# A change to a kernel

A Trainium2 kernel in raw Bass. Each change is traced through the code before it is run; then its result is given, and at the end why.

## The inputs

The reference program's inputs, by name, type and shape:

~~~text
L0_attn_x: float32 [8, 1024, 128]
L0_attn_A_log: float32 [128, 16]
L0_attn_D_param: float32 [128]
L0_attn_Wd: float32 [128, 128]
L0_attn_bd: float32 [128]
L0_attn_WB: float32 [128, 16]
L0_attn_bB: float32 [16]
L0_attn_WC: float32 [128, 16]
L0_attn_bC: float32 [16]
L0_attn_Wr: float32 [128, 4]
L0_attn_br: float32 [4]
L0_attn_up_w: float32 [4, 128, 512]
L0_attn_up_b: float32 [4, 512]
L0_attn_down_w: float32 [4, 512, 128]
L0_attn_down_b: float32 [4, 128]
L0_attn_ln_w: float32 [128]
L0_attn_ln_b: float32 [128]
L0_ffn_w_gate: int32 [384, 128]
L0_ffn_w_up: int32 [384, 128]
L0_ffn_w_down: int32 [128, 384]
~~~

## The kernel

This version passes the check below. Parts that the changes do not touch are left out, as marked.

~~~python
from contextlib import ExitStack
import numpy as np
import concourse.bass as bass
from concourse import mybir
F32 = mybir.dt.float32
# ... lines 6 to 11 stand in the diff
NB, L, D = 8, 1024, 128
S = 16
E, F = 4, 512
NF = F // 128
H = 384
NH = H // 128
HALF = 512
NJ = HALF // 128
EPS = 1e-5
INV127 = 1.0 / 127.0
CLIP_B, CLIP_H = 2.0, 100.0
# ... lines 23 to 89 stand in the diff
        before, count = 0, None
        per = {"P": 0, "B": 0, "C": 0}
        for t in PE_STEPS:
            n = sum(x == bank for x in banks_of(t[2:]))
            per[t[1]] += n
            if t[1:] == (stage, *task):
                count = before + k + 1
            if self.runs[t[1]]:
# ... lines 98 to 104 stand in the diff
        def sb(name, shape, dt=F32):
            return ctx.enter_context(nc.sbuf_tensor(name, shape, dt))
        def pb(name, shape, dt=F32):
            return ctx.enter_context(nc.psum_tensor(name, shape, dt))
        def sem(name):
# ... lines 110 to 117 stand in the diff
        a_sb = sb("a_sb", [D, S])
        a_max = sb("a_max", [D, 1])
# ... lines 120 to 126 stand in the diff
        lnb_sb = sb("lnb_sb", [128, D])
        ident_wr = sb("ident_wr", [128, DE])
        ident = ident_wr[:, 0:D]
# ... lines 130 to 136 stand in the diff
        xT_sb = sb("xT_sb", [D, L])
        zb = sb("zb", [D, L])
# ... lines 139 to 153 left out
        delta = sb("delta", [D, L])
        dx = sb("dx", [D, L])
        x_again = sb("x_again", [D, L])
        decay = sb("decay", [D, NDECAY, L])
        inp = sb("inp", [D, L])
        state = sb("state", [D, L])
        prod = sb("prod", [D, NPROD, L])
# ... lines 161 to 174 stand in the diff
        x1h = sb("x1h", [D, HALF], F32R)
        x1l = sb("x1l", [D, HALF], F32R)
        hh = sb("hh", [128, NH, HALF])
        x2 = sb("x2", [128, 2, NJ, D])
# ... lines 179 to 181 left out
        rstd = sb("rstd", [128, 2, NJ])
# ... lines 183 to 188 stand in the diff
        filled = {n: sem(f"filled_{n}") for n in bank}
# ... lines 190 to 196 stand in the diff
        consts_ready = sem("consts_ready")
# ... lines 198 to 200 left out
        out_done = [sem(f"out_done{c}") for c in range(2)]
# ... lines 202 to 207 left out
        x_scaled = sem("x_scaled")
# ... lines 209 to 220 left out
        slow_steps = sem("slow_steps")
# ... lines 222 to 227 stand in the diff
        rstd_steps = sem("rstd_steps")
        normed = [sem(f"normed{c}") for c in range(2)]
# ... lines 230 to 241 stand in the diff
        def half(t, c):
            return t[:, c * HALF:(c + 1) * HALF]
        def by_token(n):
            return bank[n][:, :].rearrange("p (j d) -> p j d", j=NJ)
        block = ctx.enter_context(nc.Block())
        @block.sync
        def _(sp_):
            sp_.dma_start(xT_sb[:, :], xT[0]).then_inc(xT_in, 16)
            for dst, src in (
                (wd_sb[:, :], wd), (wbc_sb[:, :], wbc), (ident, ident_c), (bd_sb[:, :], bd), (bbc_sb[:, :], bbc),
# ... lines 252 to 277 stand in the diff
                    sp_.dma_start(xT_sb[:, :], xT[b]).then_inc(xT_in, 16)
                if it.runs["A"]:
                    b = it.b["A"]
# ... lines 281 to 301 stand in the diff
            def scan_operand(it, s, which):
                b = it.b["A"]
                ps, ready, used = (psB, b_ready, state_ready) if which == 0 else (psC, c_ready, prod_ready)
                wait(pe, used, S * b + s)
# ... lines 306 to 310 left out
            def fill(it, name, stage, task, k=0):
                wait(pe, drained[name], it.fills(name, stage, task, k) - 1)
            def run(it, stage, name, *args):
# ... lines 314 to 344 left out
                if name == "y_turn":
                    wait(pe, added, S * (b + 1))
                    for n, (j0, j1) in enumerate(Y_GROUPS):
                        t = banks[n]
                        fill(it, t, stage, task, n // 2)
                        for j in range(j0, j1):
# ... lines 351 to 377 stand in the diff
                    wait(pe, normed[c], 3 * b + 2)
                    fill(it, "T", stage, task)
                    for j in range(NJ):
                        mm = pe.transpose(bank["T"][:, j * 128:(j + 1) * 128], x1[:, c, j, :], ident)
# ... lines 382 to 388 stand in the diff
                        fill(it, u, stage, task, n // 2)
                        pe.matmul(bank[u][:, :], w[:, m * 128:(m + 1) * 128], x1h[:, :], start=True, stop=False)
                        pe.matmul(bank[u][:, :], w[:, m * 128:(m + 1) * 128], x1l[:, :], start=False, stop=True
                                  ).then_inc(filled[u], 1)
# ... lines 393 to 422 left out
        def _(act):
# ... lines 424 to 428 left out
            def run(it, stage, name, *args):
# ... lines 430 to 470 left out
                if name == "decay":
                    for s in range(*args):
                        if s == 0:
                            act.wait_ge(delta_next, b + 1)
                        wait(act, state_ready, S * b + s - NDECAY + 1)
# ... lines 476 to 498 stand in the diff
                    nc.scalar.activation(x1h[:, :], bank["T"][:, :], ACT.Copy).then_inc(x_high[c], 1)
                if name == "norm":
                    c, n = args
                    src, dst = ((moe, moe), (attn, x1), (x2, x2))[n]
                    act.wait_ge(rstd_ready[c], 3 * b + n + 1)
                    for j in range(NJ):
# ... lines 505 to 510 stand in the diff
                        u, nth = f"U{m % 2}", m // 2
                        act.wait_ge(filled[u], it.fills(u, stage, ("ff_up", c), nth))
                        nc.scalar.activation(hh[:, m, :], bank[u][:, :], ACT.Silu, scale=INV127
                                             ).then_inc(drained[u], 1)
# ... lines 515 to 522 left out
        def _(dve):
            v = nc.vector
            steps = [0]
            def setup(ins):
# ... lines 527 to 533 stand in the diff
            setup(v.memset(limits[:, 0:2], SAFE_B))
            setup(v.memset(limits[:, 2:3], SAFE_H))
            dve.wait_ge(first_in, 16 * FIRST)
# ... lines 537 to 540 left out
            setup(v.tensor_reduce(a_max[:, :], a_sb[:, :], X, ALU.max))
# ... lines 542 to 563 stand in the diff
                dve.wait_ge(x_again_in, 16 * (b + 1))
                v.tensor_tensor(inp[:, :], delta[:, :], psB[:, :], ALU.mult).then_inc(slow_steps, 1)
# ... lines 566 to 587 left out
            def run(it, stage, name, *args):
# ... lines 589 to 591 left out
                    v.tensor_reduce(bmax[:, :], bank["T"][:, 0:64 * NJ].rearrange("p (j s) -> p j s", s=32)[:, :, 0:S],
                                    X, ALU.max, apply_absolute_value=True).then_inc(drained["T"], 1)
# ... lines 594 to 607 left out
                    v.tensor_tensor_reduce(half(bnd, c), half(next_delta, c), bank["T"][:, :], 1.0, 0.0,
                                           ALU.mult, ALU.max, peak[:, c:c + 1]).then_inc(drained["T"], 1)
                if name == "majorant":
# ... lines 611 to 619 left out
                    v.tensor_tensor(over[:, :], peak[:, :], limits[:, :], ALU.is_gt).then_inc(flag_steps, 1)
                if name == "flag":
                    dve.wait_ge(filled["T"], it.fills("T", "P", ("flag",)))
                    v.tensor_reduce(clip_flag[:, :], bank["T"][0:1, 0:3], X, ALU.max).then_inc(drained["T"], 1)
# ... lines 624 to 668 stand in the diff
                        src = attn
                    else:
                        dve.wait_ge(filled["D"], it.fills("D", stage, ("ff_down", c)))
                        wait(dve, out_done[c], 16 * b)
                        v.scalar_tensor_tensor(out=x2[:, c, :, :].rearrange("p j d -> p (j d)"), in0=bank["D"][:, :],
                                               scalar=INV127, in1=x1[:, c, :, :].rearrange("p j d -> p (j d)"),
                                               op0=ALU.mult, op1=ALU.add).then_inc(drained["D"], 1)
# ... lines 676 to 691 left out
                    v.tensor_tensor(x1l[:, :], bank["T"][:, :], x1h[:, :].bitcast(F32), ALU.subtract
                                    ).then_inc(drained["T"], 1)
                if name == "ff_mul":
                    (c,) = args
                    for m in range(NH):
                        gate, up = f"U{m % 2}", f"U{(m + NH) % 2}"
                        dve.wait_ge(drained[gate], it.fills(gate, stage, ("ff_up", c), m // 2))
                        dve.wait_ge(filled[up], it.fills(up, stage, ("ff_up", c), (m + NH) // 2))
                        v.scalar_tensor_tensor(out=hh[:, m, :], in0=bank[up][:, :], scalar=INV127, in1=hh[:, m, :],
                                               op0=ALU.mult, op1=ALU.mult).then_inc(drained[up], 1)
            def body(it):
# ... lines 703 to 708 stand in the diff
                    v.tensor_tensor(dx[:, :], next_delta[:, :], xT_sb[:, :], ALU.mult).then_inc(dx_ready, 1)
# ... lines 710 to 748 left out
        def _(pool):
            g = nc.gpsimd
            def run(it, stage, name, *args):
# ... lines 752 to 757 left out
                if name == "bound_input":
                    pool.wait_ge(x_scaled, 2 * b + 1)
# ... lines 760 to 778 stand in the diff
                    wait(pool, normed[c], 3 * b + n)
# ... lines 780 to 798 left out
            def body(it):
# ... lines 800 to 804 left out
                for s in range(S):
                    for t in it.tasks(POOL_STEPS, 2 * s):
                        run(it, *t)
                    if it.runs["A"]:
                        pool.wait_ge(prod_ready, S * b + s + 1)
                        if s == 0:
# ... lines 811 to 817 stand in the diff
                        run(it, *t)
            iterate(pool, body)
def kernel(**inputs):
# ... lines 821 to 827 left out
    bcb = np.concatenate([a["attn_bB"], a["attn_bC"]])
# ... lines 829 to 842 stand in the diff
    }
    nc = bacc.Bacc("TRN2", target_bir_lowering=False, num_devices=1)
    feed, args = {}, []
    for name, v in arrays.items():
        v = np.ascontiguousarray(v)
        feed[f"in_{name}"] = v
        args.append(nc.dram_tensor(f"in_{name}", v.shape, mybir.dt.from_np(v.dtype), kind="ExternalInput").ap())
# ... lines 850 to 853 left out
~~~

## The check

Each version is built for the chip and then run in the instruction-level simulator with its race detector on. The run must end, and the outputs must be finite and agree with the reference within bounds. A version can fail by a data race, a semaphore race, a deadlock, NaN or inf, wrong values, a read of memory that it has not written, or a refusal by the build. The simulator fills memory that was never written with NaN and refuses most reads of bytes that still belong to an earlier tile. The race detector takes semaphore waits and drains, with what follows from them, as order. Queue order serves between TensorE's matmuls and transposes, except in the row-tile case below; on another engine it does not order a compute instruction's write after an earlier compute instruction's read, whatever the distance. It also counts as data races, when nothing orders them, two engines on one PSUM bank and 32-partition quadrant, reads included; two matmuls from different row tiles of one tiling mode into one bank and quadrant; and two Pool instructions in which different Q7 cores both read or both write the same 16 partitions, the cores being counted from each operand's start partition. A wait on an engine's compute instruction covers its earlier compute instructions. Most reads of SBUF or PSUM bytes last written under another tensor's name are refused, padding included.

## Change 1, to the kernel above

~~~diff
--- before.py
+++ after.py
@@ -6,6 +6,7 @@
 F32R = mybir.dt.float32r
 BF16 = mybir.dt.bfloat16
 I32 = mybir.dt.int32
+U32 = mybir.dt.uint32
 ALU = mybir.AluOpType
 ACT = mybir.ActivationFunctionType
 X = mybir.AxisListType.X
@@ -23,67 +24,79 @@
 SAFE_B, SAFE_H = 1.98, 90.0
 NDECAY = 8
 NPROD = 4
-FIRST, LATE = 8, 8
-SETUP_IDENTITY, SETUP = 7, 20
+FIRST, LATE = 8, 6
+SETUP_IDENTITY, SETUP = 7, 12
 Y_GROUPS = [(0, 3), (3, 6), (6, 8)]
 DE = D + E
+ROWS = 128
+NBLK = L // ROWS + E - 1
+GROUPS = [(0, 4), (4, 8), (8, NBLK)]
+NW = 3
+W_DOWN, W_UPB, W_DOWNB = F, 2 * F, 2 * F + NF
+W_COLS = 2 * F + NF + D
 PE_STEPS = [
-    (0, 'C', 'ff_up', 0), (0, 'B', 'y_turn'), (2, 'B', 'up', 0), (3, 'C', 'ff_down', 0),
-    (4, 'B', 'up', 1), (4, 'B', 'down', 0), (6, 'B', 'down', 1), (7, 'B', 'up', 2),
-    (9, 'B', 'up', 3), (10, 'P', 'z'), (11, 'P', 'bc'), (11, 'B', 'down', 2),
-    (13, 'B', 'down', 3), (14, 'P', 'b_turn'), (15, 'C', 'x_turn', 1), (16, 'B', 'up', 4),
-    (17, 'B', 'up', 5), (18, 'C', 'ff_up', 1), (19, 'B', 'down', 4), (20, 'B', 'down', 5),
-    (22, 'C', 'ff_down', 1), (23, 'B', 'up', 6), (24, 'P', 'b_spread', 0), (24, 'B', 'up', 7),
-    (25, 'P', 'b_spread', 1), (26, 'B', 'down', 6), (29, 'B', 'down', 7), (30, 'P', 'flag'),
-    (30, 'B', 'x_turn', 0),
+    (0, 'B', 'y_turn'), (5, 'B', 'rank'), (10, 'P', 'z'), (11, 'P', 'bc'), (13, 'P', 'b_turn'),
+    (14, 'B', 'sort_turn', 0), (14, 'B', 'sort_turn', 1), (15, 'B', 'sort_turn', 2), (15, 'B', 'up', 0),
+    (15, 'C', 'x_turn', 0), (16, 'B', 'up', 1), (16, 'B', 'down', 0), (17, 'B', 'up', 2), (17, 'B', 'down', 1),
+    (17, 'C', 'ff_up', 0), (18, 'B', 'up', 3), (18, 'B', 'down', 2), (19, 'B', 'up', 4), (19, 'B', 'down', 3),
+    (20, 'C', 'ff_down', 0), (20, 'B', 'up', 5), (20, 'B', 'down', 4), (21, 'B', 'up', 6), (21, 'B', 'down', 5),
+    (22, 'C', 'x_turn', 1), (22, 'B', 'up', 7), (22, 'B', 'down', 6), (23, 'C', 'ff_up', 1),
+    (24, 'B', 'up', 8), (24, 'B', 'down', 7), (24, 'P', 'b_spread', 0), (25, 'P', 'b_spread', 1),
+    (25, 'B', 'up', 9), (25, 'B', 'down', 8), (26, 'C', 'ff_down', 1), (26, 'B', 'up', 10), (26, 'B', 'down', 9),
+    (28, 'B', 'down', 10), (30, 'P', 'flag'),
 ]
 ACT_STEPS = [
-    (0, 'C', 'gate', 0), (1, 'B', 'y_copy'), (2, 'B', 'silu', 0), (3, 'B', 'silu', 1),
-    (4, 'B', 'router_exp'), (4, 'C', 'norm', 1, 0), (4, 'A', 'decay', 4, 9), (8, 'B', 'silu', 2), (9, 'B', 'silu', 3),
-    (9, 'C', 'norm', 0, 2), (10, 'P', 'z_copy'), (11, 'C', 'norm', 1, 1), (11, 'A', 'decay', 9, 12), (12, 'P', 'bc_copy'), (12, 'P', 'softplus'),
-    (14, 'P', 'bc_mid'), (15, 'C', 'x_high', 1), (16, 'B', 'silu', 4), (17, 'B', 'silu', 5),
-    (18, 'C', 'gate', 1), (19, 'B', 'norm', 0, 0), (19, 'A', 'decay', 12, 16), (23, 'B', 'silu', 6), (24, 'B', 'silu', 7),
-    (24, 'C', 'norm', 1, 2), (24, 'P', 'x_scaled'), (25, 'P', 'decay_bound'), (26, 'B', 'norm', 0, 1),
-    (26, 'P', 'decay', 0, 4), (30, 'B', 'x_high', 0),
+    (1, 'B', 'y_copy'), (3, 'B', 'router_exp'), (4, 'A', 'decay', 4, 9), (10, 'P', 'z_copy'),
+    (11, 'C', 'norm', 0, 0), (11, 'A', 'decay', 9, 12), (12, 'P', 'bc_copy'), (12, 'P', 'softplus'),
+    (13, 'P', 'bc_mid'), (14, 'C', 'norm', 1, 0), (14, 'B', 'sort_copy', 0), (15, 'B', 'sort_copy', 1),
+    (15, 'C', 'norm', 0, 1), (15, 'B', 'sort_copy', 2), (15, 'B', 'silu', 0), (16, 'C', 'x_high', 0),
+    (16, 'B', 'silu', 1), (17, 'B', 'silu', 2), (17, 'C', 'gate', 0), (18, 'B', 'silu', 3),
+    (19, 'B', 'silu', 4), (19, 'A', 'decay', 12, 16), (20, 'B', 'silu', 5), (20, 'C', 'norm', 1, 1),
+    (21, 'B', 'silu', 6), (22, 'C', 'x_high', 1), (22, 'B', 'silu', 7), (22, 'C', 'norm', 0, 2),
+    (23, 'C', 'gate', 1), (24, 'P', 'x_scaled'), (24, 'B', 'silu', 8), (25, 'B', 'silu', 9),
+    (25, 'P', 'decay_bound'), (26, 'B', 'silu', 10), (26, 'P', 'decay', 0, 4), (28, 'C', 'norm', 1, 2),
 ]
 DVE_STEPS = [
-    (0, 'C', 'ff_mul', 0), (2, 'B', 'router_shift'), (2, 'C', 'stats', 1, 0),
-    (4, 'C', 'ff_sum', 0), (5, 'B', 'router_pick'), (5, 'B', 'weigh', 0),
-    (7, 'B', 'weigh', 1), (8, 'C', 'stats', 1, 1), (14, 'B', 'weigh', 2), (14, 'B', 'weigh', 3), (15, 'P', 'b_max'),
-    (16, 'B', 'stats', 0, 0), (16, 'C', 'x_low', 1), (17, 'P', 'bc_low'), (19, 'C', 'ff_mul', 1), (20, 'P', 'delta'), (20, 'B', 'weigh', 4), (21, 'B', 'stats', 0, 1),
-    (21, 'B', 'weigh', 5), (22, 'C', 'ff_sum', 1), (24, 'P', 'bound', 0),
-    (26, 'P', 'bound', 1), (28, 'B', 'weigh', 6), (28, 'P', 'majorant'),
-    (30, 'B', 'weigh', 7), (30, 'P', 'flag'), (31, 'B', 'x_low', 0),
+    (2, 'B', 'router_shift'), (4, 'B', 'router_pick'), (6, 'B', 'slots'),
+    (10, 'C', 'combine', 0), (10, 'C', 'stats', 0, 0), (13, 'C', 'combine', 1), (13, 'C', 'stats', 1, 0),
+    (14, 'P', 'b_max'), (14, 'C', 'stats', 0, 1), (16, 'C', 'x_low', 0), (17, 'P', 'bc_low'),
+    (17, 'B', 'result', 0), (18, 'C', 'ff_mul', 0), (18, 'B', 'result', 1), (19, 'B', 'result', 2),
+    (19, 'C', 'stats', 1, 1), (20, 'B', 'result', 3), (20, 'P', 'delta'), (21, 'B', 'result', 4),
+    (21, 'C', 'ff_sum', 0), (22, 'B', 'result', 5), (22, 'C', 'x_low', 1), (23, 'B', 'result', 6),
+    (24, 'C', 'ff_mul', 1), (24, 'B', 'result', 7), (24, 'P', 'bound', 0), (26, 'P', 'bound', 1),
+    (26, 'B', 'result', 8), (27, 'C', 'ff_sum', 1), (27, 'B', 'result', 9), (28, 'P', 'majorant'),
+    (29, 'B', 'result', 10), (30, 'P', 'flag'),
 ]
 POOL_STEPS = [
-    (2, 'C', 'rstd', 1, 0), (5, 'C', 'affine', 1), (5, 'C', 'rstd', 0, 2), (7, 'B', 'mix', 0),
-    (7, 'B', 'mix', 1), (10, 'C', 'rstd', 1, 1), (12, 'P', 'bc_rest'), (14, 'B', 'mix', 2),
-    (14, 'B', 'mix', 3), (17, 'B', 'rstd', 0, 0), (19, 'B', 'affine', 0), (21, 'C', 'rstd', 1, 2),
-    (21, 'B', 'mix', 4), (23, 'B', 'mix', 5), (24, 'B', 'rstd', 0, 1), (25, 'P', 'bound_input'),
-    (28, 'B', 'mix', 6), (30, 'B', 'mix', 7),
+    (2, 'C', 'gather', 0), (2, 'C', 'gather', 1), (3, 'C', 'gather', 2), (3, 'C', 'gather', 3),
+    (4, 'C', 'gather', 4), (4, 'C', 'gather', 5), (5, 'C', 'gather', 6), (5, 'C', 'gather', 7),
+    (7, 'B', 'scatter', 0), (7, 'B', 'scatter', 1), (8, 'B', 'scatter', 2), (8, 'B', 'scatter', 3),
+    (9, 'B', 'scatter', 4), (9, 'B', 'scatter', 5), (10, 'B', 'scatter', 6), (10, 'B', 'scatter', 7),
+    (11, 'C', 'rstd', 0, 0), (12, 'C', 'affine', 0), (12, 'P', 'bc_rest'), (14, 'C', 'rstd', 1, 0),
+    (15, 'C', 'rstd', 0, 1), (16, 'C', 'affine', 1), (20, 'C', 'rstd', 1, 1), (21, 'C', 'rstd', 0, 2),
+    (25, 'P', 'bound_input'), (28, 'C', 'rstd', 1, 2),
 ]
 def banks_of(task):
     name = task[0]
     if name in ("z", "bc"):
         return ["U0", "U1"]
     if name == "up":
-        return ["U0", "U1"] * (NF // 2)
+        return [f"U{task[1] % 2}"]
     if name == "ff_up":
         return ["U0", "U1"] * NH
     if name == "y_turn":
         return ["T", "D", "T"]
-    if name == "down":
-        return ["T"] if task[1] in (0, 3, 5) else ["D"]
+    if name in ("down", "sort_turn"):
+        return ["T"] if task[1] % 2 else ["D"]
     return ["D"] if name == "ff_down" else ["T"]
 class Iteration:
     def __init__(self, i):
-        full = not isinstance(i, int)
         offset = {"P": 1, "A": 0, "B": -1, "C": -2}
         self.b, self.runs, self.ran = {}, {}, {}
         for stage, d in offset.items():
             self.b[stage] = i + d
-            self.runs[stage] = full or 0 <= i + d < NB
-            self.ran[stage] = i + d if full else min(max(i + d, 0), NB)
+            self.runs[stage] = 0 <= i + d < NB
+            self.ran[stage] = min(max(i + d, 0), NB)
     def tasks(self, steps, step):
         return [t[1:] for t in steps if t[0] == step and self.runs[t[1]]]
     def fills(self, bank, stage=None, task=(), k=0):
@@ -98,7 +111,7 @@
                 before += n
         assert count is not None or stage is None
         return sum(per[s] * self.ran[s] for s in per) + (count or 0)
-def ssm_moe_ffn_kernel(nc, xT, x, a_log, d_param, wd, bd, wbc, bbc, wr, br, up_w, up_b, down_w, down_b,
+def ssm_moe_ffn_kernel(nc, xT, x, a_log, d_param, wd, bd, wbc, bbc, wr, br, w_pack, aux,
                        ln_w, ln_b, wg, wu, wdn, ident_c, sel_c, rev_c, out):
     ctx = ExitStack()
     with ctx:
@@ -110,8 +123,6 @@
             return ctx.enter_context(nc.semaphore(name))
         wd_sb = sb("wd_sb", [D, D])
         wbc_sb = sb("wbc_sb", [D, 128])
-        up_sb = sb("up_sb", [D, E, F])
-        down_sb = sb("down_sb", [128, E * NF, D])
         wg_sb = sb("wg_sb", [D, H], F32R)
         wu_sb = sb("wu_sb", [D, H], F32R)
         wdn_sb = sb("wdn_sb", [128, NH, D])
@@ -120,7 +131,7 @@
         dpar = sb("dpar", [D, 1])
         bd_sb = sb("bd_sb", [D, 1])
         bbc_sb = sb("bbc_sb", [128, 1])
-        upb_sb = sb("upb_sb", [128, E * NF])
+        aux_sb = sb("aux_sb", [128, 128 + L // ROWS + NBLK])
         br_sb = sb("br_sb", [128, E])
         rev_sb = sb("rev_sb", [128, E])
         lnw_sb = sb("lnw_sb", [128, D])
@@ -130,7 +141,9 @@
         identb = sb("identb", [128, 128], BF16)
         selcol = sb("selcol", [128, 2 * S])
         sel = sb("sel", [128, 2 * S, 128], BF16)
-        bias_down = sb("bias_down", [128, E, NJ, D], BF16)
+        lower = sb("lower", [128, 128], BF16)
+        onesb = sb("onesb", [128, 128], BF16)
+        ones_e = sb("ones_e", [128, E])
         ones_col = sb("ones_col", [128, 1])
         minus_half = sb("minus_half", [128, NJ])
         limits = sb("limits", [128, 3])
@@ -161,14 +174,26 @@
         yacc = sb("yacc", [D, L])
         y = sb("y", [D, L])
         xt = sb("xt", [128, 2, NJ, D])
-        ytok = sb("ytok", [128, 2 * NJ, DE])
+        ytok = sb("ytok", [128, 2, 2 * NJ, DE])
         rs = sb("rs", [128, 2 * NJ, E])
         ex = sb("ex", [128, 2 * NJ, E])
-        rsmall = sb("rsmall", [128, 4, 2 * NJ])
+        rsmall = sb("rsmall", [128, 3, 2 * NJ])
+        top_w = sb("top_w", [128, 2, 2 * NJ])
         rcode = sb("rcode", [128, 2 * NJ, E])
-        top_w = sb("top_w", [128, 2 * NJ, E])
-        hid = sb("hid", [128, 2, NF, HALF])
-        weighed = sb("weighed", [128, 2, NJ, D])
+        chosen = sb("chosen", [128, 2 * NJ, E], BF16)
+        over_size = sb("over_size", [128, E, L // ROWS])
+        n_blocks = sb("n_blocks", [128, E])
+        first_block = sb("first_block", [128, 1 + E])
+        place = sb("place", [128, 2 * NJ, E])
+        passed = sb("passed", [1, NBLK, E - 1])
+        slot = sb("slot", [128, 2, 2 * NJ], I32)
+        block_expert = sb("block_expert", [1, 2, NBLK], I32)
+        weights = sb("weights", [128, NW, W_COLS])
+        y_sorted = sb("y_sorted", [128, NBLK, D])
+        yT_sorted = sb("yT_sorted", [D, NBLK, ROWS])
+        hid = sb("hid", [128, 2, NF, ROWS])
+        result = sb("result", [128, NBLK, D])
+        chosen_out = sb("chosen_out", [128, 2 * NJ, D])
         moe = sb("moe", [128, 2, NJ, D])
         attn = sb("attn", [128, 2, NJ, D])
         x1 = sb("x1", [128, 2, NJ, D])
@@ -183,6 +208,8 @@
         minus_mean = sb("minus_mean", [128, 2, NJ])
         shift = sb("shift", [128, 2, NJ])
         minus_one = sb("minus_one", [128, NJ])
+        rows_in = nc.dram_tensor("rows_in", (NBLK * ROWS, D), F32, kind="Internal").ap()
+        rows_out = nc.dram_tensor("rows_out", (NBLK * ROWS, D), F32, kind="Internal").ap()
         psB = pb("psB", [D, L])
         psC = pb("psC", [D, L])
         bank = {n: pb("ps" + n, [128, HALF]) for n in ("U0", "U1", "D", "T")}
@@ -190,7 +217,7 @@
         drained = {n: sem(f"drained_{n}") for n in bank}
         first_in = sem("first_in")
         consts_in = sem("consts_in")
-        bias_rows_in = sem("bias_rows_in")
+        zeroed = sem("zeroed")
         ff_in = sem("ff_in")
         setup_dve = sem("setup_dve")
         setup_act = sem("setup_act")
@@ -222,6 +249,17 @@
         stats_local = sem("stats_local")
         router_steps = sem("router_steps")
         router_exp = sem("router_exp")
+        chosen_ready = sem("chosen_ready")
+        slot_steps = sem("slot_steps")
+        slots_ready = sem("slots_ready")
+        blocks_ready = sem("blocks_ready")
+        scattered = sem("scattered")
+        sorted_in = [sem(f"sorted_in{g}") for g in range(len(GROUPS))]
+        turned = sem("turned")
+        weights_in = [sem(f"weights_in{n}") for n in range(NW)]
+        result_ready = sem("result_ready")
+        stored = sem("stored")
+        gathered = sem("gathered")
         mixed = sem("mixed")
         stats_steps = [sem(f"stats_steps{c}") for c in range(2)]
         rstd_ready = [sem(f"rstd_ready{c}") for c in range(2)]
@@ -230,12 +268,12 @@
         affine_steps = [sem(f"affine_steps{c}") for c in range(2)]
         x_high = [sem(f"x_high{c}") for c in range(2)]
         def wait(eng, s, value):
-            if not isinstance(value, int) or value > 0:
+            if value > 0:
                 eng.wait_ge(s, value)
         def first_scan(it):
-            return isinstance(it.b["A"], int) and it.b["A"] == 0
+            return it.b["A"] == 0
         def first_moe(it):
-            return isinstance(it.b["B"], int) and it.b["B"] == 0
+            return it.b["B"] == 0
         def iterate(eng, body):
             for i in range(-1, NB + 2):
                 body(Iteration(i))
@@ -252,26 +290,43 @@
                 (a_sb[:, :], a_log), (dpar[:, :], d_param), (selcol[:, :], sel_c),
             ):
                 sp_.dma_start(dst, src).then_inc(first_in, 16)
-            stage = hid[:, 0, :, :].rearrange("p n t -> p (n t)").bitcast(I32)
+            stage = prod[:, 0:2, :].rearrange("p n t -> p (n t)").bitcast(I32)
             for k, w in enumerate((wg, wu, wdn)):
                 dst = stage[:, k * H:(k + 1) * H]
                 if k == 2:
                     dst = dst.rearrange("p (m d) -> p m d", m=NH)
                     w = w.rearrange("(m p) d -> p m d", p=128)
                 sp_.dma_start(dst, w).then_inc(ff_in, 16)
-            sp_.wait_ge(setup_dve, 1)
-            for row in (0, 64, 96):
-                sp_.dma_start(y[row:row + 1, 0:E * D], down_b).then_inc(bias_rows_in, 16)
             for dst, src in (
                 (ident_wr[:, D:DE], wr), (rev_sb[:, :], rev_c.to_broadcast([128, E])),
                 (br_sb[:, :], br.to_broadcast([128, E])),
                 (lnw_sb[:, :], ln_w.to_broadcast([128, D])), (lnb_sb[:, :], ln_b.to_broadcast([128, D])),
-                (upb_sb[:, :], up_b), (up_sb[:, :, :], up_w.rearrange("e d f -> d e f")),
-                (down_sb[:, :, :], down_w.rearrange("e (n p) d -> p (e n) d", p=128)),
+                (aux_sb[:, :], aux),
             ):
                 sp_.dma_start(dst, src).then_inc(consts_in, 16)
+            sp_.wait_ge(setup_dve, 1)
+            zeros = moe[:, :, :, :].rearrange("p c j d -> p (c j) d")
+            for k0, k1 in ((0, 8), (8, NBLK)):
+                sp_.dma_start(rows_in.rearrange("(k p) d -> p k d", p=ROWS)[:, k0:k1, :], zeros[:, 0:k1 - k0, :]
+                              ).then_inc(zeroed, 16)
+            def load_weights(b, k):
+                q = NBLK * b + k
+                if k == 0:
+                    sp_.wait_ge(blocks_ready, b + 1)
+                wait(sp_, result_ready, q - NW + 1)
+                e = sp_.value_load(block_expert[0:1, b % 2, k:k + 1], min_val=0, max_val=E - 1)
+                sp_.dma_start(weights[:, q % NW, :], w_pack[bass.ds(e, 1), :, :].rearrange("o p w -> p (o w)")
+                              ).then_inc(weights_in[q % NW], 16)
+            def store(b, g):
+                k0, k1 = GROUPS[g]
+                sp_.wait_ge(result_ready, NBLK * b + k1)
+                if g == 0:
+                    wait(sp_, stored, 16 * len(GROUPS) * b)
+                    wait(sp_, gathered, 16 * 2 * NJ * b)
+                sp_.dma_start(rows_out.rearrange("(k p) d -> p k d", p=ROWS)[:, k0:k1, :], result[:, k0:k1, :]
+                              ).then_inc(stored, 16)
             def body(it):
-                if it.runs["P"] and not (isinstance(it.b["P"], int) and it.b["P"] == 0):
+                if it.runs["P"] and it.b["P"] > 0:
                     b = it.b["P"]
                     wait(sp_, x_scaled, 2 * b)
                     wait(sp_, dx_ready, b)
@@ -281,21 +336,31 @@
                     wait(sp_, prod_ready, S * b)
                     wait(sp_, x_again_in, 16 * b)
                     sp_.dma_start(x_again[:, :], xT[b]).then_inc(x_again_in, 16)
-                if it.runs["B"]:
-                    b = it.b["B"]
+                if it.runs["C"]:
+                    b = it.b["C"]
                     for c in range(2):
                         wait(sp_, affine_steps[c], 3 * b)
                         sp_.dma_start(xt[:, c, :, :], x[b].rearrange("(c j p) d -> c p j d", p=128, c=2)[c]
                                       ).then_inc(xt_in[c], 16)
-                if it.runs["C"]:
-                    b = it.b["C"]
-                    for c in range(2):
-                        wait(sp_, normed[c], 3 * b + 3)
-                        sp_.dma_start(out[b].rearrange("(c j p) d -> c p j d", p=128, c=2)[c], x2[:, c, :, :]
-                                      ).then_inc(out_done[c], 16)
+                if it.runs["B"]:
+                    b = it.b["B"]
+                    for k in range(NW):
+                        load_weights(b, k)
+                    sp_.wait_ge(scattered, 16 * 2 * NJ * (b + 1))
+                    wait(sp_, turned, len(GROUPS) * b)
+                    for g, (k0, k1) in enumerate(GROUPS):
+                        sp_.dma_start(y_sorted[:, k0:k1, :], rows_in.rearrange("(k p) d -> p k d", p=ROWS)[:, k0:k1, :]
+                                      ).then_inc(sorted_in[g], 16)
+                    for k in range(NW, NBLK):
+                        load_weights(b, k)
+                        if k == NW + 3:
+                            store(b, 0)
+                    store(b, 1)
+                    store(b, 2)
             iterate(sp_, body)
             for c in range(2):
                 sp_.wait_ge(out_done[c], 16 * NB)
+            sp_.wait_ge(stored, 16 * len(GROUPS) * NB)
             sp_.wait_ge(x_again_in, 16 * NB)
         @block.tensor
         def _(pe):
@@ -351,27 +416,51 @@
                             mm = pe.matmul(bank[t][:, (j - j0) * DE:(j - j0 + 1) * DE],
                                            y[:, j * 128:(j + 1) * 128], ident_wr[:, :], start=True, stop=True)
                         mm.then_inc(filled[t], 1)
+                if name == "rank":
+                    pe.wait_ge(chosen_ready, b + 1)
+                    fill(it, "T", stage, task)
+                    one_hot = chosen[:, :, :].rearrange("p j e -> p (j e)")
+                    n = 2 * NJ * E
+                    pe.matmul(bank["T"][:, 0:n], lower[:, :], one_hot, start=True, stop=False, skip_group_check=True)
+                    for r in range(1, 2 * NJ):
+                        pe.matmul(bank["T"][:, r * E:n], onesb[:, :], one_hot[:, 0:n - r * E], start=False,
+                                  stop=False, skip_group_check=True)
+                    for j in range(2 * NJ):
+                        mm = pe.matmul(bank["T"][:, n:n + E], onesb[:, :], chosen[:, j, :], start=False,
+                                       stop=(j == 2 * NJ - 1), skip_group_check=True)
+                    mm.then_inc(filled["T"], 1)
+                if name == "sort_turn":
+                    (g,) = args
+                    (t,) = banks
+                    pe.wait_ge(sorted_in[g], 16 * (b + 1))
+                    fill(it, t, stage, task)
+                    k0, k1 = GROUPS[g]
+                    for k in range(k0, k1):
+                        mm = pe.transpose(bank[t][:, (k - k0) * ROWS:(k - k0 + 1) * ROWS], y_sorted[:, k, :], ident)
+                    mm.then_inc(filled[t], 1)
                 if name == "up":
-                    c, e = divmod(args[0], E)
+                    (k,) = args
+                    (u,) = banks
+                    q = NBLK * b + k
+                    pe.wait_ge(weights_in[q % NW], 16 * (q // NW + 1))
+                    g = [k0 <= k < k1 for k0, k1 in GROUPS].index(True)
+                    pe.wait_ge(turned, len(GROUPS) * b + g + 1)
+                    fill(it, u, stage, task)
                     for f in range(NF):
-                        fill(it, banks[f], stage, task, f // 2)
-                        pe.matmul(bank[banks[f]][:, :], up_sb[:, e, f * 128:(f + 1) * 128], half(y, c),
-                                  start=True, stop=True).then_inc(filled[banks[f]], 1)
+                        mm = pe.matmul(bank[u][:, f * ROWS:(f + 1) * ROWS], weights[:, q % NW, f * 128:(f + 1) * 128],
+                                       yT_sorted[:, k, :], start=True, stop=True)
+                    mm.then_inc(filled[u], 1)
                 if name == "down":
-                    k = args[0]
-                    e = k % E
-                    d = banks[0]
+                    (k,) = args
+                    (d,) = banks
+                    q = NBLK * b + k
+                    u = f"U{k % 2}"
                     fill(it, d, stage, task)
-                    pe.matmul(bank[d][:, :], sel[:, 0, :],
-                              bias_down[:, e, :, :].rearrange("p j d -> p (j d)"), start=True, stop=False,
-                              skip_group_check=True)
-                    for u in ("U0", "U1"):
-                        wait(pe, drained[u], it.fills(u, "B", ("up", k), 1))
-                    for j in range(NJ):
-                        for f in range(NF):
-                            mm = pe.matmul(bank[d][:, j * 128:(j + 1) * 128],
-                                           hid[:, k % 2, f, j * 128:(j + 1) * 128], down_sb[:, e * NF + f, :],
-                                           start=False, stop=(f == NF - 1), skip_group_check=True)
+                    pe.wait_ge(drained[u], it.fills(u, "B", ("up", k)))
+                    for f in range(NF):
+                        mm = pe.matmul(bank[d][:, 0:D], hid[:, k % 2, f, :],
+                                       weights[:, q % NW, W_DOWN + f * D:W_DOWN + (f + 1) * D],
+                                       start=(f == 0), stop=(f == NF - 1))
                     mm.then_inc(filled[d], 1)
                 if name == "x_turn":
                     (c,) = args
@@ -382,7 +471,7 @@
                     mm.then_inc(filled["T"], 1)
                 if name == "ff_up":
                     (c,) = args
-                    wait(pe, drained["T"], it.fills("T", stage, ("x_turn", c)) if c else it.fills("T"))
+                    pe.wait_ge(drained["T"], it.fills("T", stage, ("x_turn", c)))
                     for n in range(2 * NH):
                         w, m = (wg_sb, wu_sb)[n // NH], n % NH
                         u = banks[n]
@@ -476,23 +565,34 @@
                         nc.scalar.activation(decay[:, s % NDECAY, :], next_delta[:, :], ACT.Exp, scale=a_sb[:, s:s + 1]
                                              ).then_inc(decay_ready, 1)
                 if name == "y_copy":
-                    wait(act, mixed, 8 * b)
+                    wait(act, mixed, 2 * (b - 1))
                     for n, (j0, j1) in enumerate(Y_GROUPS):
                         t = banks_of(("y_turn",))[n]
                         act.wait_ge(filled[t], it.fills(t, "B", ("y_turn",), n // 2))
-                        nc.scalar.activation(ytok[:, j0:j1, :].rearrange("p j d -> p (j d)"),
+                        nc.scalar.activation(ytok[:, b % 2, j0:j1, :].rearrange("p j d -> p (j d)"),
                                              bank[t][:, 0:(j1 - j0) * DE], ACT.Copy).then_inc(drained[t], 1)
                 if name == "router_exp":
-                    act.wait_ge(router_steps, 9 * b + 3)
+                    act.wait_ge(router_steps, 7 * b + 3)
                     nc.scalar.activation(ex[:, :, :], rs[:, :, :], ACT.Exp).then_inc(router_exp, 1)
+                if name == "sort_copy":
+                    (g,) = args
+                    (t,) = banks_of(("sort_turn", g))
+                    k0, k1 = GROUPS[g]
+                    act.wait_ge(filled[t], it.fills(t, "B", ("sort_turn", g)))
+                    wait(act, result_ready, NBLK * b)
+                    ins = nc.scalar.activation(yT_sorted[:, k0:k1, :].rearrange("p k t -> p (k t)"),
+                                               bank[t][:, 0:(k1 - k0) * ROWS], ACT.Copy).then_inc(drained[t], 1)
+                    act.wait_ge(drained[t], it.fills(t, "B", ("sort_turn", g)))
+                    act.sem_inc(turned, 1)
                 if name == "silu":
-                    k = args[0]
+                    (k,) = args
+                    q = NBLK * b + k
+                    u = f"U{k % 2}"
+                    act.wait_ge(filled[u], it.fills(u, "B", ("up", k)))
                     for f in range(NF):
-                        u = banks_of(("up", k))[f]
-                        act.wait_ge(filled[u], it.fills(u, "B", ("up", k), f // 2))
-                        nc.scalar.activation(hid[:, k % 2, f, :], bank[u][:, :], ACT.Silu,
-                                             bias=upb_sb[:, (k % E) * NF + f:(k % E) * NF + f + 1]
-                                             ).then_inc(drained[u], 1)
+                        ins = nc.scalar.activation(hid[:, k % 2, f, :], bank[u][:, f * ROWS:(f + 1) * ROWS], ACT.Silu,
+                                                   bias=weights[:, q % NW, W_UPB + f:W_UPB + f + 1])
+                    ins.then_inc(drained[u], 1)
                 if name == "x_high":
                     (c,) = args
                     act.wait_ge(filled["T"], it.fills("T", stage, ("x_turn", c)))
@@ -505,6 +605,10 @@
                         ins = nc.scalar.activation(dst[:, c, j, :], src[:, c, j, :], ACT.Identity,
                                                    bias=shift[:, c, j:j + 1], scale=rstd[:, c, j:j + 1])
                     ins.then_inc(normed[c], 1)
+                    if n == 2:
+                        act.wait_ge(normed[c], 3 * b + 3)
+                        act.dma_start(out[b].rearrange("(c j p) d -> c p j d", p=128, c=2)[c], x2[:, c, :, :]
+                                      ).then_inc(out_done[c], 16)
                 if name == "gate":
                     (c,) = args
                     for m in range(NH):
@@ -527,7 +631,7 @@
                 steps[0] += 1
                 ins.then_inc(setup_dve, 1)
                 dve.wait_ge(setup_dve, steps[0])
-            setup(v.memset(y[:, 0:E * D], 0.0))
+            setup(v.memset(moe[:, :, :, :], 0.0))
             setup(v.memset(ones_col[:, :], 1.0))
             setup(v.memset(minus_half[:, :], -0.5))
             setup(v.memset(minus_one[:, :], -1.0))
@@ -542,22 +646,13 @@
             v.memset(peak[:, :], 0.0).then_inc(consts_ready, 1)
             dve.wait_ge(consts_ready, 2)
             dve.wait_ge(ff_in, 48)
-            stage = hid[:, 0, :, :].rearrange("p n t -> p (n t)").bitcast(I32)
+            stage = prod[:, 0:2, :].rearrange("p n t -> p (n t)").bitcast(I32)
             setup(v.tensor_copy(wg_sb[:, :], stage[:, 0:H]))
             setup(v.tensor_copy(wu_sb[:, :], stage[:, H:2 * H]))
             setup(v.tensor_copy(wdn_sb[:, :, :].rearrange("p m d -> p (m d)"), stage[:, 2 * H:3 * H]))
-            dve.wait_ge(bias_rows_in, 48)
-            row = y[:, 0:E * D]
-            part = weighed[:, 0, :, :].rearrange("p j d -> p (j d)")[:, 0:E * D // 2].bitcast(BF16)
-            setup(v.tensor_copy(part, row))
-            setup(v.tensor_tensor(row[64:128, :], row[64:128, :], part[64:128, :], ALU.subtract))
-            setup(v.tensor_copy(part[64:128, :], row[64:128, :]))
-            setup(v.tensor_tensor(part[96:128, :], row[96:128, :], part[96:128, :], ALU.subtract))
-            for j in range(NJ):
-                setup(v.tensor_copy(bias_down[:, :, j, :], part.rearrange("p (e d) -> p e d", e=E)))
             assert steps[0] == SETUP
-            def wide(t, n, d):
-                return t.rearrange("p (n o) -> p n o", o=1).to_broadcast([128, n, d])
+            def wide(t, n, d, partitions=128):
+                return t.rearrange("p (n o) -> p n o", o=1).to_broadcast([partitions, n, d])
             def fast_input(s):
                 v.tensor_tensor(psB[:, :], dx[:, :], psB[:, :], ALU.mult).then_inc(inp_ready, 1)
             def slow_input(b, s):
@@ -624,45 +719,86 @@
                     dve.wait_ge(drained["T"], it.fills("T", "P", ("flag",)))
                 if name == "router_shift":
                     dve.wait_ge(drained["T"], it.fills("T", "B", ("y_turn",), 1))
-                    v.tensor_tensor(rs[:, :, :], ytok[:, :, D:DE],
+                    v.tensor_tensor(rs[:, :, :], ytok[:, b % 2, :, D:DE],
                                     br_sb[:, :].rearrange("p (o e) -> p o e", o=1).to_broadcast([128, 2 * NJ, E]),
                                     ALU.add).then_inc(router_steps, 1)
-                    dve.wait_ge(router_steps, 9 * b + 1)
+                    dve.wait_ge(router_steps, 7 * b + 1)
                     v.tensor_reduce(rsmall[:, 0, :], rs[:, :, :], X, ALU.max).then_inc(router_steps, 1)
-                    dve.wait_ge(router_steps, 9 * b + 2)
+                    dve.wait_ge(router_steps, 7 * b + 2)
                     v.tensor_tensor(rs[:, :, :], rs[:, :, :], wide(rsmall[:, 0, :], 2 * NJ, E), ALU.subtract
                                     ).then_inc(router_steps, 1)
-                    dve.wait_ge(router_steps, 9 * b + 3)
+                    dve.wait_ge(router_steps, 7 * b + 3)
                     v.scalar_tensor_tensor(out=rcode[:, :, :], in0=rs[:, :, :], scalar=0.0,
                                            in1=rev_sb[:, :].rearrange("p (o e) -> p o e", o=1).to_broadcast([128, 2 * NJ, E]),
                                            op0=ALU.is_equal, op1=ALU.mult).then_inc(router_steps, 1)
                 if name == "router_pick":
-                    dve.wait_ge(router_steps, 9 * b + 4)
+                    dve.wait_ge(router_steps, 7 * b + 4)
                     v.tensor_reduce(rsmall[:, 1, :], rcode[:, :, :], X, ALU.max).then_inc(router_steps, 1)
+                    dve.wait_ge(router_steps, 7 * b + 5)
+                    v.tensor_tensor(chosen[:, :, :], rcode[:, :, :], wide(rsmall[:, 1, :], 2 * NJ, E), ALU.is_equal
+                                    ).then_inc(chosen_ready, 1)
                     dve.wait_ge(router_exp, b + 1)
                     v.tensor_reduce(rsmall[:, 2, :], ex[:, :, :], X, ALU.add).then_inc(router_steps, 1)
-                    dve.wait_ge(router_steps, 9 * b + 6)
-                    v.reciprocal(rsmall[:, 3, :], rsmall[:, 2, :]).then_inc(router_steps, 1)
-                    v.tensor_tensor(top_w[:, :, :], rcode[:, :, :], wide(rsmall[:, 1, :], 2 * NJ, E), ALU.is_equal
-                                    ).then_inc(router_steps, 1)
-                    dve.wait_ge(router_steps, 9 * b + 8)
-                    v.tensor_tensor(top_w[:, :, :], top_w[:, :, :], wide(rsmall[:, 3, :], 2 * NJ, E), ALU.mult
-                                    ).then_inc(router_steps, 1)
-                if name == "weigh":
-                    k = args[0]
-                    c, e = divmod(k, E)
+                    dve.wait_ge(router_steps, 7 * b + 6)
+                    v.reciprocal(top_w[:, b % 2, :], rsmall[:, 2, :]).then_inc(router_steps, 1)
+                if name == "slots":
+                    n = 2 * NJ * E
+                    t = bank["T"]
+                    sizes = aux_sb[:, 128:128 + L // ROWS]
+                    numbers = aux_sb[0:1, 128 + L // ROWS:128 + L // ROWS + NBLK]
+                    dve.wait_ge(filled["T"], it.fills("T", "B", ("rank",)))
+                    v.tensor_tensor(over_size[:, :, :], wide(t[:, n:n + E], E, L // ROWS),
+                                    sizes.rearrange("p (o k) -> p o k", o=1).to_broadcast([128, E, L // ROWS]),
+                                    ALU.is_gt).then_inc(slot_steps, 1)
+                    dve.wait_ge(slot_steps, 5 * b + 1)
+                    v.tensor_reduce(n_blocks[:, :], over_size[:, :, :], X, ALU.add).then_inc(slot_steps, 1)
+                    dve.wait_ge(slot_steps, 5 * b + 2)
+                    v.tensor_tensor_scan(first_block[:, 1:1 + E], ones_e[:, :], n_blocks[:, :], 0.0, ALU.mult, ALU.add
+                                         ).then_inc(slot_steps, 1)
+                    dve.wait_ge(slot_steps, 5 * b + 3)
+                    v.scalar_tensor_tensor(out=place[:, :, :],
+                                           in0=first_block[:, 0:E].rearrange("p (o e) -> p o e", o=1
+                                                                             ).to_broadcast([128, 2 * NJ, E]),
+                                           scalar=float(ROWS), in1=t[:, 0:n].rearrange("p (j e) -> p j e", e=E),
+                                           op0=ALU.mult, op1=ALU.add).then_inc(drained["T"], 1)
+                    v.tensor_tensor(passed[:, :, :], wide(numbers, NBLK, E - 1, 1),
+                                    first_block[0:1, 1:E].rearrange("p (o e) -> p o e", o=1
+                                                                    ).to_broadcast([1, NBLK, E - 1]),
+                                    ALU.is_ge).then_inc(slot_steps, 1)
+                    dve.wait_ge(drained["T"], it.fills("T", "B", ("rank",)))
+                    v.tensor_tensor(place[:, :, :], place[:, :, :], chosen[:, :, :], ALU.mult).then_inc(slot_steps, 1)
+                    dve.wait_ge(slot_steps, 5 * b + 4)
+                    with nc.allow_low_precision(reason="whole numbers"):
+                        v.tensor_reduce(block_expert[:, b % 2, :], passed[:, :, :], X, ALU.add
+                                        ).then_inc(blocks_ready, 1)
+                        dve.wait_ge(slot_steps, 5 * b + 5)
+                        v.tensor_reduce(slot[:, b % 2, :], place[:, :, :], X, ALU.add).then_inc(slots_ready, 1)
+                if name == "result":
+                    (k,) = args
+                    q = NBLK * b + k
                     (d,) = banks_of(("down", k))
                     dve.wait_ge(filled[d], it.fills(d, "B", ("down", k)))
-                    dve.wait_ge(router_steps, 9 * (b + 1))
-                    wait(dve, mixed, 8 * b + k - 1)
-                    v.tensor_tensor(weighed[:, k % 2, :, :], by_token(d),
-                                    top_w[:, c * NJ:(c + 1) * NJ, e:e + 1].to_broadcast([128, NJ, D]), ALU.mult
+                    wait(dve, stored, 16 * len(GROUPS) * b)
+                    v.tensor_tensor(result[:, k, :], bank[d][:, 0:D], weights[:, q % NW, W_DOWNB:W_DOWNB + D], ALU.add
                                     ).then_inc(drained[d], 1)
+                    dve.wait_ge(drained[d], it.fills(d, "B", ("down", k)))
+                    dve.sem_inc(result_ready, 1)
+                if name == "combine":
+                    (c,) = args
+                    dve.wait_ge(gathered, 16 * 2 * NJ * (b + 1))
+                    dve.wait_ge(router_steps, 7 * (b + 1))
+                    wait(dve, affine_steps[c], 3 * b)
+                    for j in range(NJ):
+                        n = c * NJ + j
+                        ins = v.scalar_tensor_tensor(out=moe[:, c, j, :], in0=chosen_out[:, n, :],
+                                                     scalar=top_w[:, b % 2, n:n + 1], in1=ytok[:, b % 2, n, 0:D],
+                                                     op0=ALU.mult, op1=ALU.add)
+                    ins.then_inc(mixed, 1)
                 if name in ("stats", "ff_sum"):
                     c = args[0]
                     n = 2 if name == "ff_sum" else args[1]
                     if n == 0:
-                        dve.wait_ge(mixed, 8 * b + 4 * (c + 1))
+                        dve.wait_ge(mixed, 2 * b + c + 1)
                         src = moe
                     elif n == 1:
                         dve.wait_ge(affine_steps[c], 3 * (b + 1))
@@ -703,6 +839,10 @@
                 b = it.b["A"]
                 if first_moe(it):
                     dve.wait_ge(consts_in, 16 * LATE)
+                    v.memset(first_block[:, 0:1], 0.0)
+                    v.memset(ones_e[:, :], 1.0)
+                    v.memset(onesb[:, :], 1.0)
+                    v.tensor_copy(lower[:, :], aux_sb[:, 0:128])
                 if it.runs["A"]:
                     dve.wait_ge(parts_ready, b + 1)
                     v.tensor_copy(bc_parts[:, :], parts[:, :]).then_inc(bc_parts_ready, 1)
@@ -760,19 +900,26 @@
                     for c in range(2):
                         pool.wait_ge(drained["T"], it.fills("T", "P", ("b_spread", c)))
                         g.tensor_tensor(half(bnd, c), half(bnd, c), half(x_abs, c), ALU.mult).then_inc(bnd_ready, 1)
-                if name == "mix":
-                    k = args[0]
-                    c, e = divmod(k, E)
-                    dst = moe[:, c, :, :]
-                    (d,) = banks_of(("down", k))
-                    pool.wait_ge(drained[d], it.fills(d, "B", ("down", k)))
-                    if e == 0:
-                        wait(pool, affine_steps[c], 3 * b)
-                        pool.wait_ge(drained["T"], it.fills("T", "B", ("y_turn",), 1))
-                    wait(pool, mixed, 8 * b + k)
-                    g.tensor_tensor(dst, ytok[:, c * NJ:(c + 1) * NJ, 0:D] if e == 0 else dst,
-                                    weighed[:, k % 2, :, :], ALU.add
-                                    ).then_inc(mixed, 1)
+                if name == "scatter":
+                    (n,) = args
+                    if n == 0:
+                        pool.wait_ge(zeroed, 32)
+                        pool.wait_ge(slots_ready, b + 1)
+                        for t in ("T", "D"):
+                            pool.wait_ge(drained[t], it.fills(t, "B", ("y_turn",), 1 if t == "T" else 0))
+                        for m in range(len(GROUPS)):
+                            wait(pool, sorted_in[m], 16 * b)
+                        wait(pool, scattered, 16 * 2 * NJ * b)
+                    g.indirect_dma_start(rows_in, bass.IndirectOffsetOnAxis(slot[:, b % 2, n:n + 1].bitcast(U32), 0),
+                                         ytok[:, b % 2, n, 0:D], None).then_inc(scattered, 16)
+                if name == "gather":
+                    (n,) = args
+                    if n == 0:
+                        pool.wait_ge(stored, 16 * len(GROUPS) * (b + 1))
+                        wait(pool, mixed, 2 * b)
+                    g.indirect_dma_start(chosen_out[:, n, :], None, rows_out,
+                                         bass.IndirectOffsetOnAxis(slot[:, b % 2, n:n + 1].bitcast(U32), 0)
+                                         ).then_inc(gathered, 16)
                 if name == "rstd":
                     c, n = args
                     pool.wait_ge(stats_steps[c], 6 * b + 2 * n + 2)
@@ -811,7 +958,8 @@
                             pool.wait_ge(x_scaled, 2 * (b + 1))
                         wait(pool, added, S * b + s)
                         if s == S - 1 and it.runs["B"]:
-                            pool.wait_ge(filled["U1"], it.fills("U1", "B", ("up", 7), 1))
+                            pool.wait_ge(filled["T"], it.fills("T", "B", ("y_turn",), 1))
+                            pool.wait_ge(filled["D"], it.fills("D", "B", ("y_turn",)))
                         g.tensor_tensor((y if s == S - 1 else yacc)[:, :], prod[:, s % NPROD, :],
                                         (xD if s == 0 else yacc)[:, :], ALU.add).then_inc(added, 1)
                     for t in it.tasks(POOL_STEPS, 2 * s + 1):
@@ -829,14 +977,24 @@
     sel = np.zeros((128, 2 * S), np.float32)
     for row in (0, 64, 96):
         sel[row:row + 2 * S] = np.eye(2 * S, dtype=np.float32)
+    up_w, down_w = a["attn_up_w"], a["attn_down_w"]
+    w_pack = np.concatenate([
+        up_w, down_w.reshape(E, NF, 128, D).transpose(0, 2, 1, 3).reshape(E, 128, NF * D),
+        a["attn_up_b"].reshape(E, NF, 128).transpose(0, 2, 1),
+        np.broadcast_to(a["attn_down_b"].reshape(E, 1, D), (E, 128, D)),
+    ], axis=2)
+    aux = np.concatenate([
+        np.triu(np.ones((128, 128), np.float32), 1),
+        np.broadcast_to(np.arange(L // ROWS, dtype=np.float32) * ROWS, (128, L // ROWS)),
+        np.broadcast_to(np.arange(NBLK, dtype=np.float32), (128, NBLK)),
+    ], axis=1)
     arrays = {
         "xT": x.transpose(0, 2, 1), "x": x, "a_log": a["attn_A_log"], "d_param": a["attn_D_param"].reshape(D, 1),
         "wd": a["attn_Wd"], "bd": a["attn_bd"].reshape(D, 1),
         "wbc": np.concatenate([wb, wc, none, wb, wc, wb, wc], axis=1),
         "bbc": np.concatenate([bcb, pad, bcb, bcb]).reshape(128, 1),
-        "wr": a["attn_Wr"], "br": a["attn_br"].reshape(1, E), "up_w": a["attn_up_w"],
-        "up_b": a["attn_up_b"].reshape(E * NF, 128).T, "down_w": a["attn_down_w"],
-        "down_b": a["attn_down_b"].reshape(1, E * D), "ln_w": a["attn_ln_w"].reshape(1, D),
+        "wr": a["attn_Wr"], "br": a["attn_br"].reshape(1, E), "w_pack": w_pack, "aux": aux,
+        "ln_w": a["attn_ln_w"].reshape(1, D),
         "ln_b": a["attn_ln_b"].reshape(1, D), "wg": a["ffn_w_gate"].T, "wu": a["ffn_w_up"].T,
         "wdn": a["ffn_w_down"].T, "ident": np.eye(128, dtype=np.float32), "sel": sel,
         "rev": np.arange(E, 0, -1, dtype=np.float32).reshape(1, E),
~~~

### Trace

**Step 1. Hunks in order.**
- Constants: LATE 8→6, SETUP 20→12. New ROWS, NBLK = 8+4-1 = 11, GROUPS (0,4),(4,8),(8,11), NW = 3, and column offsets into a packed weight row.
- All four static step lists are rewritten. `banks_of`: `up` k uses U{k%2}; `down` and `sort_turn` use T if odd, D if even.
- `Iteration` handles only integers.
- SBUF: up_sb, down_sb, upb_sb, bias_down and weighed go. aux_sb, lower, onesb, ones_e, chosen, slot, block_expert, weights, y_sorted, yT_sorted, result and chosen_out come. ytok is doubled and hid shrinks. DRAM rows_in and rows_out are new, with new semaphores.
- Sync: staging moves to prod, rows_in is zeroed, weights are loaded by a loaded register, sorted rows are loaded and results stored.
- PE: `rank`, `sort_turn`, per-block `up` and `down`. The `ff_up` wait changes.
- ACT: y_copy with parity, sort_copy, silu per block, and the out DMA after norm 2.
- DVE: setup cut, router, slots, result, combine. Pool: scatter and gather; mix is removed.
- Host: w_pack and aux.

**Step 2. Setup counts.** The removed `setup` calls are four on `part` and `row` plus NJ = 4 copies, so 20-8 = 12 = SETUP. The consts_in loop has ident_wr, rev, br, lnw, lnb and aux, six entries = LATE. Staging uses 3*384 = 1152 of 2048 words of prod, and DVE waits `ff_in` 48. These agree.

**Step 3. Packed weights.** The widths are 512 + 512 + 4 + 128 = 1156, and W_COLS = 1024+4+128 = 1156. Offsets 512, 1024 and 1028 match the concatenation. Slot q%3 is reloaded after `result_ready` ≥ q-2, which is block q-3 finished. Its DVE result follows down, silu and up of that block, so all readers are covered.

**Step 4. Does `rank` accumulate correctly?** The first matmul has start=True on columns 0:32. Later ones add on r*4:32, then columns 32:36 begin with start=False. By the PSUM page of the Trainium skill, a first matmul clears the bits of the whole bank, so columns 32:36 are overwritten by their first write and then added to. `triu(…, 1)` gives the count of earlier partitions. The values are whole numbers and exact.

**Step 5. Slots.** `over_size` counts k with size > 128k, which is the ceiling. At most 11 blocks result. slot_steps per sample: over_size 1, n_blocks 2, scan 3, passed 4, place product 5. Waits are 5b+1, +2, +3, +4 and +5. Only one input of each DVE instruction lies in PSUM. The column first_block[0] and ones_e are memset at the first MoE body, before step 0. No gap shows.

**Step 6. DRAM order.** Scatter 0 waits `zeroed` 32, `slots_ready` and earlier `sorted_in`. Sync waits `scattered` 128(b+1) before loading. Gather waits `stored` 48(b+1), and store g=0 waits `gathered` 128b. moe's zero source is overwritten only by combine, which waits `gathered`, whose chain runs back through scatter's `zeroed` wait. It is ordered.

**Step 7. ytok and hid.** y_copy of b waits `mixed` 2(b-1), so combine of b-2 has read that half, and its scatter precedes it. For hid[k%2], silu k waits filled of up k, and PE issues down k-2 before up k (down0 before up2, down8 before up10). Both hold.

**Step 8. Bank order when B and C both run.** Do the orders on PE and DVE agree for bank D? PE's users of D are y_turn, sort_turn 0, sort_turn 2, down 0, down 2, `(20, 'C', 'ff_down', 0)`, `(20, 'B', 'down', 4)`, down 6, down 8, ff_down 1, down 10. DVE drains D in the order result 0, result 2, `(21, 'B', 'result', 4)`, `(21, 'C', 'ff_sum', 0)`, result 6, result 8, ff_sum 1, result 10. The two orders differ at ff_down 0 and down 4.

**Step 9. Numbers at i = 2** (B: b=1, C: b=0, the first time both run). Per B sample bank D has 1+2+6 = 9 fills, and ran B = 1, ran C = 0, so the base is 9. In this iteration: y_turn 10, sort_turns 11 and 12, down 0 13, down 2 14, ff_down 0 15, down 4 16.
- PE at down 4: `fill(it, d, stage, task)` waits drained D ≥ 15. Increments 10 to 14 come from y_copy, sort_copy 0, sort_copy 2, result 0 and result 2. The 15th is ff_sum 0's `.then_inc(drained["D"], 1)`.
- DVE at result 4: `dve.wait_ge(filled[d], it.fills(d, "B", ("down", k)))` waits filled D ≥ 16, which down 4 alone supplies.
- ff_sum 0 stands after result 4 in the same list. `tasks` preserves list order within step 21.

**Step 10. Can anything else satisfy either wait?** A later D drain would need a later PE fill, but PE is held at down 4 in its in-order queue. DVE's wait blocks its own stream, so ff_sum 0 cannot issue. At i = 1, C does not run (b = -1), so the cycle is absent: PE goes down 2 → down 4 and DVE result 2 → result 4. At i = 2 it is certain.

**Step 11. The other shared places.** In the second half, PE has down 8, ff_down 1, down 10 and DVE has result 8, ff_sum 1, result 10: consistent. Bank T runs x_turn 0, down 1, down 3, down 5, x_turn 1, down 7 against x_low 0, result 1, 3, 5, x_low 1, result 7: consistent. On U, up 2, ff_up 0, up 3 match silu 2, gate 0, silu 3 with ff_mul 0 before result 1. Only step 9 crosses.

**Step 12. Space.** Removed about 45.4 KB per partition, added about 49.2 KB. The total cannot be formed, because several allocations are left out.

**Step 13. Weighing.** The counts, packing, slot arithmetic and DRAM ordering close. The circular wait on bank D (PE for ff_sum 0, DVE for down 4) occurs on every schedule in the third MoE-related iteration, i = 2. No earlier certain fault is visible. The forecast is a deadlock.

Verdict before the run: it deadlocks (chance of passing: 4 in 100).

### Result

The version deadlocked.

~~~text
DeadlockException: Deadlock detected!
simulate(): machine quiescent with 17 timeline(s) still parked — deadlock:
  core 0 I-16467: parked on SemWait { wait: SyncWait { sync_type: semaphore, id: 160, ant_name: Some("stats_steps0"), wait_mode: sem_ge_imm, wait_value: Some(6), wait_reg: None }, receive_overhead_ns: 8 }
  core 0 I-2309: parked on SemWait { wait: SyncWait { sync_type: semaphore, id: 106, ant_name: Some("drained_D"), wait_mode: sem_ge_imm, wait_value: Some(15), wait_reg: None }, receive_overhead_ns: 12 }
  core 0 I-381: parked on SemWait { wait: SyncWait { sync_type: semaphore, id: 156, ant_name: Some("result_ready"), wait_mode: sem_ge_imm, wait_value: Some(16), wait_reg: None }, receive_overhead_ns: 0 }
  core 0 I-5158: parked on SemWait { wait: SyncWait { sync_type: semaphore, id: 100, ant_name: Some("filled_U0"), wait_mode: sem_ge_imm, wait_value: Some(21), wait_reg: None }, receive_overhead_ns: 8 }
[cut]
~~~

## Trying a fix

Step 9 found it: I-2309 is PE's wait for drained_D 15 at down 4, which ff_sum 0 must supply, while DVE waits in result 4. I-381's result_ready 16 = 11+5 is that missing result. DVE must drain bank D in PE's order, so ff_sum 0 belongs before result 4.

~~~diff
--- before.py
+++ after.py
@@ -62,6 +62,6 @@
     (14, 'P', 'b_max'), (14, 'C', 'stats', 0, 1), (16, 'C', 'x_low', 0), (17, 'P', 'bc_low'),
     (17, 'B', 'result', 0), (18, 'C', 'ff_mul', 0), (18, 'B', 'result', 1), (19, 'B', 'result', 2),
-    (19, 'C', 'stats', 1, 1), (20, 'B', 'result', 3), (20, 'P', 'delta'), (21, 'B', 'result', 4),
-    (21, 'C', 'ff_sum', 0), (22, 'B', 'result', 5), (22, 'C', 'x_low', 1), (23, 'B', 'result', 6),
+    (19, 'C', 'stats', 1, 1), (20, 'B', 'result', 3), (20, 'P', 'delta'), (21, 'C', 'ff_sum', 0),
+    (21, 'B', 'result', 4), (22, 'B', 'result', 5), (22, 'C', 'x_low', 1), (23, 'B', 'result', 6),
     (24, 'C', 'ff_mul', 1), (24, 'B', 'result', 7), (24, 'P', 'bound', 0), (26, 'P', 'bound', 1),
     (26, 'B', 'result', 8), (27, 'C', 'ff_sum', 1), (27, 'B', 'result', 9), (28, 'P', 'majorant'),
~~~

ff_sum 0 waits for fill 15, which PE gives before down 4, and its drain opens fill 16 for result 4. Counts come from PE_STEPS, so none moves, and the order of the stats tasks and the space stay the same. Banks T, U0 and U1 show no other crossing. The risk is a race or wrong value that the deadlock hid in stage C or the last iterations, partly in left-out lines. Chance of passing: 80 in 100.

The patched version passed the check.

The run confirms that bank D's crossed order was the fault and that no second one stood behind it in the simulator; the patched version was not run on a chip. The patch cures the fault with one exchange in DVE_STEPS and takes back no part of the change. Result 4 now waits behind ff_sum 0 in DVE's queue, an order that PE's list already imposed. No other printed place needs mending.

## Why change 1 failed

The deciding rule comes from the code: engines that share a counted bank must visit it in the same order. Before the change bank D kept it: PE had ff_down 0, downs 1, 2 and 4, ff_down 1, downs 6 and 7, and DVE had ff_sum 0, weighs 1, 2 and 4, ff_sum 1, weighs 6 and 7.

A chip would hang too (not run): the waits are real semaphore waits on in-order streams, and the Trainium skill's page on hangs names unsatisfiable waits as a cause.

The trace in hindsight. The forecast of a deadlock was right, and by the true cause: steps 8 to 10 decide it and hold.

Two statements are false:
- Step 6: "is overwritten only by combine". ACT's norm with n = 0 also writes moe, through `(moe, moe)`. It follows combine, so the ordering conclusion stands.
- Step 13: "the third MoE-related iteration, i = 2". Stage B first runs at i = 1, so i = 2 is its second.

Step 11 did not list ff_up 1 on the U banks. There up 7, ff_up 1, up 8 match silu 7, gate 1, silu 8. The pass of the patched version settles for the simulator the doubts about rank, slots, DRAM order and space.

To carry over. When static task lists of several engines are rewritten and a PSUM bank is guarded by counted fills and drains, list the bank's users in PE order and in each draining engine's order for an iteration where all stages run; a swapped pair is a cycle when the later fill waits for the earlier drain.
